# Linear-attention layer followed by routed top-two experts and a shared expert

A Trainium2 kernel in raw Bass, and a series of changes to it. Each change is traced through the code, then its result is given.

The kernel first walks over eight batches of 1024 tokens: the tensor, scalar and vector engines compute linear attention, a residual, a normalised row per token, the router and the shared expert, with results held in `keep`. The Pool engine scatters every token row twice, once per chosen expert, into `slots_dram`, using four `lane_out` semaphores in turn. The expert phase then runs 72 units of 256 rows: the sync engine loads weights and rows, the tensor engine does gate, up and down products in PSUM banks, and Pool scatters the results to `routed_dram`. A last stage loads each batch's pair of expert rows, adds them to the shared result, normalises in groups and stores the output. Each engine runs its own instruction stream, and counted semaphores alone order them.

## The inputs

The reference program's inputs, by name, type and shape:

~~~text
L0_attn_x: float32 [8, 1024, 128]
L0_attn_W_qkv: float32 [128, 384]
L0_attn_b_qkv: float32 [384]
L0_attn_W_proj: float32 [128, 128]
L0_attn_b_proj: float32 [128]
L0_ffn_ln_scale: float32 [128]
L0_ffn_ln_bias: float32 [128]
L0_ffn_gate_w: float32 [8, 128]
L0_ffn_Wg: float32 [8, 128, 256]
L0_ffn_Wu: float32 [8, 128, 256]
L0_ffn_Wd: float32 [8, 256, 128]
L0_ffn_sWg: float32 [128, 256]
L0_ffn_sWu: float32 [128, 256]
L0_ffn_sWd: float32 [256, 128]
~~~

## The kernel

This version passes the check below. Parts that the changes do not touch are left out, as marked.

~~~python
import concourse.bass as bass
from concourse import mybir
from contextlib import ExitStack
import math
P = 128
E = 128
B, S = 8, 1024
NT = S // P
HEADS, D = 16, 8
INTER = 256
IC = INTER // P
NE = 8
TOK = B * S
W = 2 * P
CAP = TOK + W
ROW = E + 16
UNITS = 2 * TOK // W + NE
SLOTS = NE * CAP + NE * W
PADS = 2 * (NE * W + NE * W)
TILES = 2
WSLOTS = 4
XDEEP = 4
SLOTS_C = 4
LANES = 4
C_ADD_AT = (9, 14)
C_GROUPS = ((0, 1, 8), (1, 2, 8), (3, 2, 8), (5, 2, 6), (7, 1, 4))
C_HELD = 3
QU = 8
GROUPS = UNITS // QU
HALF = QU // 2
HALVES = UNITS // HALF
YB = 4
FIRST = 5
WINDOW = 2
N1 = 32
N2 = UNITS - N1
J1 = N1 // QU
SEG = 3 * NE
FIRST_DONE = 48
SECOND_DONE = 64
LN_EPS = 1e-5
EPS = 1e-5
SHIFT = 17
WARM = 24
PHI_NEXT_AT = (20, 23)
PHI_1_AT = (5, 9, 13, 16, 20)
THIRD = 0.375
U_REST = 4
X_STATS_AT = (18, 19, 21, 23, 32, 33, 34, 35)
PHI_AT = (13, 16, 20, 22, 24, 26, 31)
WEIGHTS_AT = (3, 4, 5, 6, 7)
ROUTER_AT = tuple(range(47, 63))
PRODUCTS_AT = (44, 51, 62, 70)
SLOTS_AT = (63, 64, 65, 66)
RANK_AT = 4
FIRST_XNORM = 4
STAGES = 7
LATE = 2
STRAND = 6
SPLIT_STEP = 45
SEVENTH = B - 2
RANKS_OF = {5: SEVENTH, 21: B - 1}
T_AT = (14, 16)
LOGITS_AT = 18
COUNT_AT = 24
X_AHEAD = 3
SLOTS7_FROM = 5
MAIN_FROM = 5
ROUTER_FROM = 18
WEIGHTS_FROM = 21
SLOTS_FROM = 22
TABLE_FROM = 24
U_AFTER = 12
UT_AFTER = (14, 16)
EXP_AFTER = {4: SEVENTH, 20: B - 1}
SCATTER_AFTER = (4, 20)
MID = 8
PADS_AFTER = 27
TABLE1_AT = tuple(range(1, 36, 2))
C_LOAD_AT = (51, 53, 55, 57, 59)
C_FROM = 53
C_STRAND = 3
C_NORM_FROM = {0: 62, 1: 67}
C_NORM_STEP = 2
PACK_AT = 5
XNT_AT = 6
Q_AT = 6
XN_TILES = {1: range(0, 4), 2: range(4, 6), 4: range(6, 8)}
EXP_AT = 5
KEEP = 2 * NT * E + NT
def program(nc, x, w_qkv, b_qkv, w_proj, b_proj, ln_scale, ln_bias, gate_w, wg, wu, wd, swg, swu, swd, out):
    f32, f32r, bf16, i32 = mybir.dt.float32, mybir.dt.float32r, mybir.dt.bfloat16, mybir.dt.int32
    ALU, ACT, AX = mybir.AluOpType, mybir.ActivationFunctionType, mybir.AxisListType
# ... lines 94 to 96 left out
    wgu_dram = nc.dram_tensor("wgu_dram", (NE, P, 2 * INTER), f32, kind="Internal").ap()
    slots_dram = nc.dram_tensor("slots_dram", (SLOTS, ROW), f32, kind="Internal").ap()
    routed_dram = nc.dram_tensor("routed_dram", (2 * TOK + PADS, E), f32, kind="Internal").ap()
    routed_v = routed_dram[0:2 * TOK, :].rearrange("(b p t) f -> b p (t f)", b=B, p=P)
    ctx = ExitStack()
    with ctx:
        def sb(name, shape, dt=f32):
            return ctx.enter_context(nc.sbuf_tensor(name, shape, dt))
        def pb(name):
            return ctx.enter_context(nc.psum_tensor(name, [P, 512], f32))
        def sem(name):
            return ctx.enter_context(nc.semaphore(name))
# ... lines 109 to 263 left out
        dve_passed, pool_passed = sem("dve_passed"), sem("pool_passed")
        att_sb, pq_sb, pk_sb, kvm_sb = sem("att_sb"), sem("pq_sb"), sem("pk_sb"), sem("kvm_sb")
        x1_done = sem("x1_done")
        r_ready, oh_ready, slots_ready, rc_ready = sem("r_ready"), sem("oh_ready"), sem("slots_ready"), sem("rc_ready")
        hid_sb, yi_sb = sem("hid_sb"), sem("yi_sb")
        shid_sb = sem("shid_sb")
        pads_ready, table_ready = sem("pads_ready"), sem("table_ready")
        res_ready = sem("res_ready")
        lane_out = [sem("lane_out0"), sem("lane_out1"), sem("lane_out2"), sem("lane_out3")]
        pads_in = sem("pads_in")
        xb_in = [sem(f"xb_in{i}") for i in range(QU)]
        y_out = [[sem(f"y_out{i}_{t}") for t in range(TILES)] for i in range(YB)]
        stored = sem("stored")
        minus_set = sem("minus_set")
        pair_in = [sem(f"pair_in{i}") for i in range(SLOTS_C)]
        pair_sum, pair_read = sem("pair_sum"), sem("pair_read")
        count1 = sem("count1")
        def of(b, n, k=0):
            return b * n + k
        def is_int(b):
            return isinstance(b, int)
        def w_unit(i):
            return wgu[0][:, i % WSLOTS, :]
        def pair(b):
            places = [wgu[1][:, i * NE // 2:(i + 1) * NE // 2, :].rearrange("p e n -> p (e n)") for i in range(2)]
            places += [pad_rows[:, :, :].rearrange("p e n -> p (e n)")[:, 0:2 * NT * E], u_rows_[:, :, :, :].rearrange("p a t n -> p (a t n)")[:, 0:2 * NT * E]]
            return places[b % SLOTS_C].rearrange("p (t c n) -> p t c n", c=2, n=E)
        def late(b):
            return is_int(b) and b >= B - LATE
        def uT_at(b):
            return xnT if is_int(b) and b == B - 1 else uT
        def kept(b, a, z):
            return keep[:, ds(b, 1), a:z].rearrange("p b n -> p (b n)")
        def schedule(step):
            for s in range(B):
                step(s, s % 2)
        def u_bank(k, i):
            return bank_t[1 if is_int(k) and k == B - 1 else 1 - i]
        def kv_bank(f, i):
            return ring[(2 * (f % 2) + 2 + i) % 4] if i < 3 else bank_p[0]
        def attn_bank(s, i):
            return bank_p[i] if i < 2 else ring[(2 * (s % 2) + 2 + i) % 4]
        def x_bank(n):
            return bank_t[0 if n < N1 else n % 2]
        def y_bank(n):
            return bank_h[n % 2]
        def has(b):
            return not is_int(b) or 0 <= b < B
        block = ctx.enter_context(nc.Block())
        @block.sync
        def _(sp):
            def load_x(b):
                if b >= 2:
                    sp.wait_ge(x_loaded[b % 2], 16 * (b // 2))
                sp.dma_start(kept(b, 0, NT * E), x_v[b, :, :]).then_inc(x_loaded[b % 2], 16)
            load_x(0)
            sp.dma_start(wqkv[:, :], w_qkv).then_inc(w_loaded, 16)
            for i in range(3):
                sp.dma_start(bias3[i:i + 1, :], b_qkv.rearrange("(a n) -> a n", a=1)).then_inc(w_loaded, 16)
            sp.dma_start(gate_t[:, :], gate_w.rearrange("e f -> f e"), allow_slow_non_contiguous=True).then_inc(w_loaded, 16)
            sp.dma_start(ln_sc[:, :], ln_scale.rearrange("(f a) -> f a", a=1)).then_inc(w_loaded, 16)
            sp.dma_start(ln_bi[:, :], ln_bias.rearrange("(f a) -> f a", a=1)).then_inc(w_loaded, 16)
# ... lines 326 to 352 left out
            def load_weights(n):
                e = sp.value_load(unit_ei[0:1, n:n + 1], min_val=0, max_val=NE - 1)
                sp.dma_start(w_unit(n), wgu_dram[ds(e, 1), :, :].rearrange("e p n -> p (e n)")).then_inc(w_in[n % WSLOTS], 16)
            def load_unit(n):
                i = n % QU
                row = sp.value_load(unit_row[0:1, n:n + 1], min_val=0, max_val=SLOTS - W)
                sp.dma_start(xb[i // HALF][:, TILES * (i % HALF):TILES * (i % HALF) + TILES, :],
                             slots_dram[ds(row, W), :].rearrange("(p t) n -> p t n", t=TILES)).then_inc(xb_in[i], 16)
            def load_pads():
                sp.wait_ge(pads_ready, 1)
                for e in range(NE):
                    row = sp.value_load(pad_i[0:1, e:e + 1], min_val=0, max_val=NE * CAP - W)
                    sp.dma_start(slots_dram[ds(row, W), :].rearrange("(p t) n -> p (t n)", t=TILES),
                                 pad_rows[:, TILES * e:TILES * e + TILES, :].rearrange("p t n -> p (t n)")).then_inc(pads_in, 16)
            def load_pair(b):
                if b >= SLOTS_C:
                    sp.wait_ge(pair_read, b - SLOTS_C + 1)
                sp.dma_start(pair(b).rearrange("p t c n -> p (t c n)"), routed_v[b, :, :]).then_inc(pair_in[b % SLOTS_C], 16)
            def store(b):
                sp.wait_ge(res_ready, b + 1)
                sp.dma_start(out_v[b, :, :], kept(b, 0, NT * E)).then_inc(stored, 16)
            sp.wait_ge(table_ready, 1)
            sp.wait_ge(w_out, 32)
            for n in range(WSLOTS):
                load_weights(n)
            for lane in lane_out:
                sp.wait_ge(lane, 16 * (2 * NT // LANES) * FIRST)
            sp.wait_ge(xnT_ps, 2 * B)
            for n in range(HALF):
                load_unit(n)
            sp.wait_ge(sum_ps, B)
            for n in range(HALF, QU):
                load_unit(n)
            for n in range(UNITS - WSLOTS):
# ... lines 387 to 396 left out
                if n == N1 - 1:
                    sp.wait_ge(pads_in, 16 * NE)
                    for lane in lane_out:
                        sp.wait_ge(lane, 16 * (2 * NT // LANES) * B)
                    for i in range(QU):
                        load_unit(N1 + i)
                if n == C_LOAD_AT[0]:
                    for place in y_out:
                        for done in place:
                            sp.wait_ge(done, 16 * HALF * (FIRST_DONE // HALF // YB))
                if n in C_LOAD_AT:
                    load_pair(C_LOAD_AT.index(n))
            for place in y_out:
                for done in place:
                    sp.wait_ge(done, 16 * HALF * (SECOND_DONE // HALF // YB))
            for b in range(FIRST, B - 1):
                load_pair(b)
            for place in range(YB):
                for done in y_out[place]:
                    sp.wait_ge(done, 16 * HALF * len(range(place, HALVES, YB)))
            load_pair(B - 1)
            for b in range(B):
                store(b)
            sp.wait_ge(stored, 16 * B)
        @block.gpsimd
        def _(pool):
            g = nc.gpsimd
            n = [0]
            def link(ins):
                n[0] += 1
                ins.then_inc(setup, 1)
            link(g.memset(ident[:, :], 0.0))
            link(g.memset(ones[:, :], 1.0))
            link(g.memset(ones_bf[:, :], 1.0))
            link(g.memset(tri[:, :], 1.0))
            link(g.memset(head_mask[:, :], 1.0))
# ... lines 433 to 452 left out
            link(g.iota(unit_no[:, :], [[1, UNITS]], base=0, channel_multiplier=0, allow_small_or_imprecise_dtypes=True))
            pool.wait_ge(setup, n[0])
            link(g.affine_select(out=ident[:, :], in_=ident[:, :], compare_op=ALU.not_equal, fill=1.0, base=0, pattern=[[-1, P]], channel_multiplier=1))
            link(g.affine_select(out=tri[:, :], in_=tri[:, :], compare_op=ALU.is_gt, fill=0.0, base=0, pattern=[[1, P]], channel_multiplier=-1))
            link(g.affine_select(out=lower8[:, :, :], in_=lower8[:, :, :], compare_op=ALU.is_ge, fill=0.0, base=0, pattern=[[1, NE], [-1, NE]], channel_multiplier=0))
            link(g.affine_select(out=lower[:, :, :], in_=lower[:, :, :], compare_op=ALU.is_ge, fill=0.0, base=0, pattern=[[1, SEG], [-1, SEG]], channel_multiplier=0))
            link(g.affine_select(out=head_mask[:, :], in_=head_mask[:, :], compare_op=ALU.is_ge, fill=0.0, base=0, pattern=[[-D, HEADS]], channel_multiplier=1))
            pool.wait_ge(setup, n[0])
            g.affine_select(out=head_mask[:, :], in_=head_mask[:, :], compare_op=ALU.is_ge, fill=0.0, base=D - 1, pattern=[[D, HEADS]], channel_multiplier=-1).then_inc(consts, 1)
            pool.wait_ge(zero_rows, 2)
            link(g.iota(spare_rows[:, :, E:E + 1], [[2, TILES * NE], [0, 1]], base=2 * TOK + 2 * NE * W, channel_multiplier=2 * TILES * NE, allow_small_or_imprecise_dtypes=True))
            link(g.iota(pad_rows[:, :, E:E + 1], [[2 * P, TILES * NE], [0, 1]], base=2 * TOK, channel_multiplier=2, allow_small_or_imprecise_dtypes=True))
            pool.wait_ge(setup, n[0])
            pool.sem_inc(spares, 1)
            pool.wait_ge(ew_loaded, 16 * (4 + NE))
            def scatter(k, par):
                pool.wait_ge(slots_ready, k + 1)
                for i in range(2 * NT):
                    t, c = divmod(i, 2)
                    at = k * 2 * NT + i
                    if at >= WINDOW:
                        pool.wait_ge(lane_out[(at - WINDOW) % LANES], 16 * ((at - WINDOW) // LANES + 1))
                    g.indirect_dma_start(slots_dram, bass.IndirectOffsetOnAxis(ap=slot_i[par][:, c * NT + t:c * NT + t + 1], axis=0),
                                         u_row[par][:, t, :], None).then_inc(lane_out[i % LANES], 16)
            def scatter_y(n):
                h, k = n // HALF, n % HALF
                if k == 0:
                    pool.wait_ge(yi_sb, h + 1)
                for t in range(TILES):
                    pool.wait_ge(y_sb, TILES * n + t + 1)
                    at = TILES * k + t
                    g.indirect_dma_start(routed_dram, bass.IndirectOffsetOnAxis(ap=yi[:, h % (2 * YB), at:at + 1], axis=0), yb[h % YB][:, at, :], None).then_inc(y_out[h % YB][t], 16)
            for k in range(SEVENTH):
                scatter(k, k % 2)
# ... lines 487 to 495 left out
        def _(pe):
            mm = nc.tensor.matmul
            pe.wait_ge(consts, 1)
            def gate_sums():
                pe.wait_ge(setup_ps, 1)
                mm(bank_h[0][:, 0:NE], ones[:, :], gate_s[:, :], start=True, stop=True)
                mm(bank_h[0][:, NE:2 * NE], ln_bi_w[:, :], gate_t[:, :], start=True, stop=True).then_inc(setup_ps, 1)
            def attn(k):
                pe.wait_ge(kvm_sb, k + 1)
                pe.wait_ge(pq_sb, 2 * k + 2)
                pe.wait_ge(pk_sb, 4 * k + 4)
                for i in range(4):
# ... lines 508 to 515 left out
                    sums = bank[:, :].rearrange("p (h n) -> p h n", h=2)[:, :, E:E + HEADS]
                    mm(sums, ones_bf[:, 0:P], eps_z[:, :, :], start=False, stop=True).then_inc(attn_ps, 1)
            def transpose_xn(f):
                pe.wait_ge(xn_act, of(f, 1, 1))
# ... lines 520 to 535 left out
            def queries(f):
                for i in range(2):
                    pe.wait_ge(xnT_sb, of(f, 2, i + 1))
                    if not is_int(f) or f > 0:
                        pe.wait_ge(att_sb, of(f, 4, i - 1))
                    if f == 0:
                        mm(bank_p[i][:, :], wqkv[:, 0:E], xnT[:, i * 512:(i + 1) * 512], start=True, stop=False)
                        pe.wait_ge(bias_set, 1)
                        mm(bank_p[i][:, :], bias_bf[:, 0:E], ones_bf[:, :], start=False, stop=True).then_inc(q_ps, 1)
                    else:
                        mm(bank_p[i][:, :], bias_bf[:, 0:E], ones_bf[:, :], start=True, stop=False)
                        mm(bank_p[i][:, :], wqkv[:, 0:E], xnT[:, i * 512:(i + 1) * 512], start=False, stop=True).then_inc(q_ps, 1)
            def keys_values(f):
                if f == 1:
# ... lines 550 to 561 left out
            def key_sums(f):
                for t in range(NT):
                    if t % 2 == 0:
                        pe.wait_ge(pk_sb, of(f, 4, t // 2 + 1))
                    last = mm(bank_t[0][:, 0:E + 1], pk[:, t, :], v1[:, t, 0:E + 1], start=t == 0, stop=t == NT - 1)
                last.then_inc(sum_ps, 1)
            def shared(m, par, stage, tiles=range(4)):
                half = 1 if stage in (3, 5, 6) else 0
                H = m * 2 + half
                k = par * 2 + half
                first = is_int(m) and m == 0 and half == 0
                def gate_up(c, which):
                    bank = ring[(k + 2 * c + which) % 4]
                    last = mm(bank[:, :], swgu[:, which * INTER + c * P:which * INTER + (c + 1) * P], uT_at(m)[:, half * 512:(half + 1) * 512], start=True, stop=True)
                    last.then_inc(sup_ps if which else sgate_ps, 1)
                if first and stage == 0:
                    pe.wait_ge(setup_ps, 3)
                if stage in (0, 3):
                    pe.wait_ge(uT_sb, of(m, 2, half + 1))
                    if half:
                        pe.wait_ge(shid_sb, of(m, 4, 1))
                    gate_up(0, 0)
                if stage in (1, 3):
                    if half:
                        pe.wait_ge(ssilu, of(m, 4, 2))
                    gate_up(0, 1)
                if stage in (2, 5):
                    if stage == 2 and not late(m):
                        pe.wait_ge(att_sb, of(m, 4, 7))
                    gate_up(1, 0)
                    if stage == 2 and not late(m):
                        pe.wait_ge(att_sb, of(m, 4, 8))
                    if not first:
                        pe.wait_ge(sy_sb, of(m, 2, half))
                    gate_up(1, 1)
                if stage in (4, 6):
                    pe.wait_ge(shid_sb, of(m, 4, 2 * half + 2))
                    for t in tiles:
                        for c in range(IC):
                            last = mm(ring[k % 4][:, t * P:(t + 1) * P], hid_s[:, half, c, t * P:(t + 1) * P], swdn[:, c * E:(c + 1) * E], start=c == 0, stop=c == IC - 1)
                    if t == 3:
                        last.then_inc(sy_ps, 1)
            def transpose_u(k, par, uses):
                for i in uses:
                    pe.wait_ge(u_act if i else u_dve, of(k, 1, 1))
                    if i == 1 and has(k + 1):
                        pe.wait_ge(kvm_sb, of(k, 1, 2))
                    if i == 1 and k == B - 1:
                        pe.wait_ge(uT_sb, 2 * k + 1)
                    for t in range(4 * i, 4 * i + 4):
                        last = nc.tensor.transpose(u_bank(k, i)[:, (t % 4) * P:(t % 4 + 1) * P], u_row[par][:, t, 0:E], ident[:, :])
                    last.then_inc(uT_ps, 1)
            def logits(k):
                for t in range(NT):
                    if t % 4 == 0:
                        pe.wait_ge(uT_sb, of(k, 2, t // 4 + 1))
                    last = mm(bank_t[1][:, t * NE:(t + 1) * NE], uT_at(k)[:, t * P:(t + 1) * P], gate_c[:, :], start=True, stop=True)
                last.then_inc(logit_ps, 1)
            def ranks(m):
                pe.wait_ge(oh_ready, of(m, 1, 1))
                o = bank_t[1]
                if m in (FIRST, B - 1):
                    mm(o[:, 128:128 + NE], ones_bf[:, 0:P], total_bf[:, :], start=True, stop=True)
                oh = oh_bf[:, :, :].rearrange("p t e -> p (t e)")
                mm(o[:, 64:128], tri[:, :], oh, start=True, stop=False)
                for s in range(1, NT):
                    mm(o[:, 64 + s * NE:128], ones_bf[:, 0:P], oh[:, 0:(NT - s) * NE], start=False, stop=False)
                mm(o[:, 64:128], ones_bf[:, 0:P], total_bf[:, :].unsqueeze(1).to_broadcast([P, NT, NE]), start=False, stop=True).then_inc(rank_ps, 1)
            def step(s, par):
                m = s - 1
                if has(s):
                    key_sums(s)
                if has(m):
                    transpose_u(m, 1 - par, range(1))
# ... lines 636 to 653 left out
            def late_stages(m):
                for stage in range(STAGES):
                    shared(m, m % 2, stage)
            def last_batch(n):
# ... lines 658 to 665 left out
                if n == COUNT_AT:
                    pe.wait_ge(oh_ready, B + 1)
                    mm(bank_t[1][:, 128:128 + NE], ones_bf[:, 0:P], total_bf[:, :], start=True, stop=True).then_inc(cnt_ps, 1)
            for _ in range(WARM):
                mm(bank_h[1][:, 0:P], ident[:, :], ident[:, :], start=True, stop=True)
# ... lines 671 to 679 left out
            def load_pack(j):
                pe.reg_load(pack_reg, unit_pack[0:1, ds(j, 1)])
            def group_experts():
                at = {i: 3 * (i if i >= 0 else QU + 2 + i) for i in range(-2, QU)}
                number = pe.snap(pack_reg, min_val=0, max_val=(1 << 3 * (QU + 2)) - 1)
                return {i: ((number >> at[i]) & (NE - 1)).with_bounds(min_val=0, max_val=NE - 1) for i in at}
            def transpose_x(x_bank_, i, j):
                k = i % QU
                pe.wait_ge(xb_in[k], (j + i // QU) * 16 + 16)
                for t in range(TILES):
                    last = nc.tensor.transpose(x_bank_[:, t * P:(t + 1) * P], xb[k // HALF][:, TILES * (k % HALF) + t, 0:E], ident[:, :])
                last.then_inc(xbT_ps, 1)
            def gate_up(j, n_, i, first):
                pe.wait_ge(w_in[i % WSLOTS], j * (16 * QU // WSLOTS) + 16 * (i // WSLOTS) + 16)
                for bank, which, done, read in ((bank_g, 0, gate_ps, silu), (bank_p, 1, up_ps, hid_sb)):
                    if not first or i >= 2:
                        pe.wait_ge(read, n_ - 1)
                    for c in range(IC):
                        last = mm(bank[i % 2][:, c * W:(c + 1) * W], w_unit(i)[:, which * INTER + c * P:which * INTER + (c + 1) * P], xbT[:, i % XDEEP, :], start=True, stop=True)
                    last.then_inc(done, 1)
            def down(n_, i, e, first):
                if not first:
# ... lines 702 to 724 left out
            def drain(j, e):
                for i in (QU - 2, QU - 1):
                    n_ = j * QU + i
                    pe.wait_ge(hid_sb, n_ + 1)
                    down(n_, i, e[i], False)
            load_pack(0)
            pe.wait_ge(sy_sb, 2 * (B - LATE))
            pe.wait_ge(att_sb, 4 * B)
            pe.wait_ge(uT_sb, 2 * (B - 1))
            for n in range(X_AHEAD):
# ... lines 735 to 762 left out
        def _(act):
            A = nc.scalar.activation
            def xnT_of(f):
                for i in range(2):
                    act.wait_ge(xnT_ps, of(f, 2, i + 1))
                    A(xnT[:, i * 512:(i + 1) * 512], bank_t[i][:, :], ACT.Copy).then_inc(xnT_sb, 1)
            def exps_q(f):
                for i in range(2):
                    act.wait_ge(q_ps, of(f, 2, i + 1))
                    A(q_e[:, i, :], bank_p[i][:, :], ACT.Exp, bias=minus1[:, 0:1]).then_inc(q_exp, 1)
            def exps_kv(f):
                for i in range(4):
                    act.wait_ge(kv_ps, of(f, 4, i + 1))
                    o = kv_bank(f, i)[:, :].rearrange("p (h n) -> p h n", h=2)
                    A(v1[:, 2 * i:2 * i + 2, 0:E], o[:, :, E:2 * E], ACT.Copy)
                    A(k_e[:, i, :, :], o[:, :, 0:E], ACT.Exp, bias=minus1[:, 0:1]).then_inc(kv_exp, 1)
            def silu_of(n):
                act.wait_ge(gate_ps, n + 1)
                A(act_g[n % XDEEP], bank_g[n % 2][:, :], ACT.Silu).then_inc(silu, 1)
            def u_of(k, par):
                act.wait_ge(norm_done, of(k, 1, 3))
                for t in range(NT // 2, NT):
                    ins = A(u_row[par][:, t, 0:E], kept(k, t * E, (t + 1) * E), ACT.Identity, bias=nb_r[par][:, t:t + 1], scale=r_r[par][:, NT + t:NT + t + 1])
                ins.then_inc(u_act, 1)
            def xn_of(f, par, tiles):
                act.wait_ge(norm_done, of(f, 1, 1))
                for t in tiles:
                    ins = A(xn[:, t, 0:E], kept(f, t * E, (t + 1) * E), ACT.Identity, bias=nb_r[par][:, NT + t:NT + t + 1], scale=r_r[par][:, 2 * NT + t:2 * NT + t + 1])
                if t == (NT - 1 if f else NT // 2 - 1):
                    ins.then_inc(xn_act, 1)
            def router_exp(m):
                act.wait_ge(r_ready, of(m, 1, 1))
                A(r_exp[:, :, :], r_in[:, :, :], ACT.Exp).then_inc(r_done, 1)
            def uT_of(k, i):
                if i:
                    A(u_row[k % 2][:, :, E], tok2[:, k * NT:(k + 1) * NT], ACT.Copy)
                act.wait_ge(uT_ps, of(k, 2, i + 1))
                A(uT_at(k)[:, i * 512:(i + 1) * 512], u_bank(k, i)[:, :], ACT.Copy).then_inc(uT_sb, 1)
            def step(s, par):
# ... lines 802 to 811 left out
                for stage in range(STAGES):
# ... lines 813 to 820 left out
                    if own and stage == EXP_AT:
                        router_exp(k)
            def shared(m, par, stage):
                half = 1 if stage in (3, 5, 6) else 0
                k = par * 2 + half
# ... lines 826 to 831 left out
                if stage in (4, 6):
                    act.wait_ge(sy_ps, of(m, 2, half + 1))
                    A(kept(m, (NT + 4 * half) * E, (NT + 4 * half + 4) * E), ring[k % 4][:, :], ACT.Copy).then_inc(sy_sb, 1)
            def late_stages(m):
                for stage in range(STAGES):
                    shared(m, m % 2, stage)
            def last_batch(n):
                m = B - 1
                if n == U_AFTER:
                    u_of(m, m % 2)
                if n in UT_AFTER:
                    uT_of(m, UT_AFTER.index(n))
                if n in EXP_AFTER:
                    router_exp(EXP_AFTER[n])
# ... lines 846 to 854 left out
            def x_of(n):
                act.wait_ge(xbT_ps, n + 1)
                A(xbT[:, n % XDEEP, :], x_bank(n)[:, 0:W], ACT.Copy).then_inc(xbT_sb, 1)
            def y_of(n):
                h, k = n // HALF, n % HALF
                act.wait_ge(y_ps, n + 1)
                if k == 0:
                    if h >= YB:
                        for done in y_out[h % YB]:
                            act.wait_ge(done, 16 * HALF * (h // YB))
                    else:
                        act.wait_ge((sum_ps, attn_ps, setup_ps, x1_done)[h], (B, 4 * B, 3, B)[h])
                for t in range(TILES):
                    at = TILES * k + t
                    A(yb[h % YB][:, at, :], y_bank(n)[:, t * E:(t + 1) * E], ACT.Copy, scale=yw[:, h % (2 * YB), at:at + 1]).then_inc(y_sb, 1)
            def c_norm(g):
                first, batches, act_tiles = C_GROUPS[g]
                act.wait_ge(rc_ready, g + 1)
                for h in range(batches):
                    for t in range(act_tiles):
                        y = kept(first + h, (NT + t) * E, (NT + t + 1) * E)
                        at = slice(h * NT + t, h * NT + t + 1)
                        ins = A(y, y, ACT.Identity, bias=shift[:, g % 2, at], scale=r_c[:, g % 2, at])
                        if t == act_tiles - 1:
                            ins.then_inc(y_normed, 1)
                        yield
            def units(a, z):
# ... lines 882 to 914 left out
        def _(dv):
            v = nc.vector
            base, n = [0], [0]
            def inc(ins):
                n[0] += 1
                ins.then_inc(dve, 1)
                return n[0]
            def wait(k=None):
                dv.wait_ge(dve, base[0] + (n[0] if k is None else k))
            def link(ins):
                inc(ins)
                wait()
# ... lines 927 to 951 left out
            def tile_stats(src, st):
                for t in range(NT):
                    k = inc(v.bn_stats(st(t), src(t)))
                    if t < NT - 1:
                        yield
                return k
            def moments(st, mean2, sums, gap, var, eps, k):
                wait(k)
                inc(v.scalar_tensor_tensor(out=sums, in0=st[:, :, 2], scalar=eps, in1=st[:, :, 5], op0=ALU.add, op1=ALU.add))
# ... lines 961 to 1003 left out
            def phi(f):
# ... lines 1005 to 1016 left out
                v.tensor_tensor(kvm[:, 0:E].rearrange("p (h m) -> p h m", m=D), bank_t[0][:, 0:E].rearrange("p (h m) -> p h m", m=D),
                                head_mask[:, :].unsqueeze(2).to_broadcast([P, HEADS, D]), ALU.mult)
                v.tensor_scalar(kvm[:, E:E + HEADS], head_mask[:, :], bank_t[0][:, E:E + 1], None, ALU.mult).then_inc(kvm_sb, 1)
                yield
            def hidden(n):
                dv.wait_ge(silu, n + 1)
                dv.wait_ge(up_ps, n + 1)
                v.tensor_tensor(hid[:, n % XDEEP, :], act_g[n % XDEEP], bank_p[n % 2][:, :], ALU.mult).then_inc(hid_sb, 1)
            def products(m, par):
                for half in range(2):
                    for c in range(2):
                        count = of(m, 4, 2 * half + c + 1)
                        dv.wait_ge(ssilu, count)
                        dv.wait_ge(sup_ps, count)
                        if not (is_int(m) and m == 0):
                            dv.wait_ge(sy_ps, of(m, 2, half - 1))
                        v.tensor_tensor(hid_s[:, half, c, :], act_s[:, c, :], ring[(par * 2 + half + 2 * c + 1) % 4][:, :], ALU.mult).then_inc(shid_sb, 1)
                        yield
            def attention(f):
                for i in range(4):
# ... lines 1037 to 1041 left out
                    for h in range(2):
                        last = v.tensor_tensor(att[:, 2 * i + h, :].rearrange("p (h m) -> p h m", m=D), a[:, h, 0:E].rearrange("p (h m) -> p h m", m=D),
                                               zr[:, i % 2, h, :].unsqueeze(2).to_broadcast([P, HEADS, D]), ALU.mult)
                    last.then_inc(att_sb, 1)
                    yield
                dv.wait_ge(att_sb, of(f, 4, 4))
            def residual(k, par):
                x1 = kept(k, 0, NT * E).rearrange("p (t n) -> p t n", n=E)
# ... lines 1050 to 1059 left out
            def x_stats(g, par):
                dv.wait_ge(x_loaded[par], (g - par) * 8 + 16)
                dv.sem_inc(dve_passed, 1)
                yield from tile_stats(lambda t: kept(g, t * E, (t + 1) * E), lambda t: st_r[par][:, NT + t, :])
                yield
            def norms(k, g, par):
# ... lines 1066 to 1077 left out
                if k is not None and (not is_int(k) or k >= 2):
                    for lane in lane_out:
                        dv.wait_ge(lane, 16 * (2 * NT // LANES) * (k - 1))
                    dv.sem_inc(dve_passed, 1)
                v.scalar_tensor_tensor(out=nb_r[par][:, a:z], in0=mean_r[:, a:z], scalar=-0.5, in1=r_r[par][:, NT + a:NT + z], op0=ALU.mult, op1=ALU.mult).then_inc(norm_done, 1)
# ... lines 1083 to 1098 left out
            def att_norm(f):
                k = yield from tile_stats(lambda t: att[:, t, :], lambda t: st_a[:, t, :])
                yield from moments(st_a[:, :, :], mean_a[:, :], sum_a[:, :], gap_a[:, :], ve_a[:, :], E * LN_EPS, k)
                yield from rsqrt(r_a[:, :], ve_a[:, :], nt_a[:, :])
            def bc(a):
                return a.unsqueeze(2).to_broadcast([P, NT, NE])
            def per_e(a):
                return a.unsqueeze(1).to_broadcast([P, NT, NE])
# ... lines 1107 to 1156 left out
            def weights(m, par):
                dv.wait_ge(r_done, of(m, 1, 1))
                c = inc(v.tensor_reduce(esum[:, :], r_exp[:, :, 0:NE], AX.X, ALU.add))
                yield
                wait(c)
                c = inc(v.scalar_tensor_tensor(out=den[:, :], in0=esum[:, :], scalar=EPS, in1=r_exp[:, :, NE], op0=ALU.mult, op1=ALU.add))
                yield
                wait(c)
                c = inc(v.tensor_scalar(den[:, :], den[:, :], 1.0, None, ALU.add))
                yield
                wait(c)
                c = inc(v.reciprocal(u_row[par][:, :, E + 2], den[:, :]))
                yield
                wait(c)
                v.scalar_tensor_tensor(out=u_row[par][:, :, E + 3], in0=r_exp[:, :, NE], scalar=-1.0, in1=u_row[par][:, :, E + 2], op0=ALU.add, op1=ALU.mult).then_inc(slots_ready, 1)
                yield
            def slots(m, par):
                dv.wait_ge(rank_ps, of(m, 1, 1))
                wait(total_at[0])
                if m == FIRST:
                    v.tensor_copy(cnt[:, :], bank_t[1][:, 128:128 + NE]).then_inc(count1, 1)
                if m == B - 1:
                    inc(v.tensor_copy(cnt2[:, :], bank_t[1][:, 128:128 + NE]))
                v.tensor_tensor(pos[:, :, :], bank_t[1][:, 64:128].rearrange("p (t e) -> p t e", e=NE), per_e(region[:, :]), ALU.add).then_inc(rank_read, 1)
                c = inc(v.tensor_tensor(total[:, :], total[:, :], total_new[:, :], ALU.add))
                yield
# ... lines 1183 to 1194 left out
            def main(s, par):
                if has(s - 1):
                    yield from residual(s - 1, 1 - par)
                    yield from norms(s - 1, s + 1 if has(s + 1) else None, 1 - par)
                    yield from u_rows(s - 1, 1 - par)
                if has(s):
                    yield from attention(s)
                    yield from att_norm(s)
            def x_first(g, par):
                yield from x_stats(g, par)
                yield from norms(None, g, par)
                if g == 1:
                    yield from x_stats(g + 1, 1 - par)
            def nothing():
                return iter(())
# ... lines 1210 to 1324 left out
            def closing(m, tail):
                yield from slots(m, m % 2)
                for _ in tail:
                    yield
                dv.wait_ge(slots_ready, B)
                v.tensor_copy(total_bf[:, :], total[:, :]).then_inc(oh_ready, 1)
                yield
            def second_last(m):
                yield from slots(m, m % 2)
                yield from weights(m, m % 2)
            def some(strand, count):
                for _ in range(count):
                    next(strand)
                    yield
# ... lines 1339 to 1378 left out
            def tails(h):
# ... lines 1380 to 1383 left out
                if h >= 2 * YB:
                    for done in y_out[h % YB]:
                        dv.wait_ge(done, 16 * HALF * (h // YB - 1))
                own = unit_ef[:, h * HALF:(h + 1) * HALF].unsqueeze(2).to_broadcast([P, HALF, TILES])
                c = inc(v.tensor_tensor(other[:, place, :].rearrange("p (u t) -> p u t", t=TILES), x_[:, :, E + 1].rearrange("p (u t) -> p u t", t=TILES), own, ALU.not_equal))
# ... lines 1389 to 1399 left out
            def unit(n):
                if n % HALF == 0:
                    for _ in tails(n // HALF):
                        pass
                hidden(n)
            def c_sums(g):
                first, batches, _ = C_GROUPS[g]
                for b in range(first, first + batches):
                    dv.wait_ge(pair_in[b % SLOTS_C], 16 * (b // SLOTS_C + 1))
                    v.tensor_tensor(pair(b)[:, :, 0, :], pair(b)[:, :, 0, :], pair(b)[:, :, 1, :], ALU.add).then_inc(pair_sum, 1)
                    yield
                    dv.wait_ge(pair_sum, b + 1)
                    shared = kept(b, NT * E, 2 * NT * E).rearrange("p (t n) -> p t n", n=E)
                    v.tensor_tensor(shared, shared, pair(b)[:, :, 0, :], ALU.add).then_inc(pair_read, 1)
                    yield
                    dv.wait_ge(pair_read, b + 1)
                    for t in range(NT):
                        c_last[g % 2] = inc(v.bn_stats(st_of[g % 2][:, (b - first) * NT + t, :], kept(b, (NT + t) * E, (NT + t + 1) * E)))
                        if t % 2:
                            yield
            def c_scale(g):
                first, batches, _ = C_GROUPS[g]
                n_t = batches * NT
                r, z = r_c[:, g % 2, 0:n_t], shift[:, g % 2, 0:n_t]
                yield from moments(st_of[g % 2][:, 0:n_t, :], mean_r[:, 0:n_t], sum_r[:, 0:n_t], gap_r[:, 0:n_t], ve[:, 0:n_t], E * LN_EPS, c_last[g % 2])
                if g >= 2:
                    dv.wait_ge(y_normed, C_GROUPS[g - 1][0])
                yield from rsqrt(r, ve[:, 0:n_t], nt_[:, 0:n_t])
                c = inc(v.scalar_tensor_tensor(out=z, in0=mean_r[:, 0:n_t], scalar=-0.5, in1=r, op0=ALU.mult, op1=ALU.mult))
                yield
                wait(c)
                z = z.rearrange("p (b t) -> p b t", b=batches)
                v.tensor_tensor(z, keep[:, first:first + batches, 2 * NT * E:KEEP], z, ALU.add).then_inc(rc_ready, 1)
                yield
            def c_norm(g):
                first, batches, act_tiles = C_GROUPS[g]
                dv.wait_ge(rc_ready, g + 1)
                for h in range(batches):
                    for t in range(act_tiles, NT):
                        y = kept(first + h, (NT + t) * E, (NT + t + 1) * E)
                        at = slice(h * NT + t, h * NT + t + 1)
                        inc(v.tensor_scalar(y, y, r_c[:, g % 2, at], shift[:, g % 2, at], ALU.mult, ALU.add))
            def c_add(g, k):
                first, batches, _ = C_GROUPS[g]
                for b in range(first, first + batches):
                    wait(k)
                    dv.wait_ge(y_normed, b + 1)
                    v.tensor_tensor(kept(b, 0, NT * E), kept(b, 0, NT * E), kept(b, NT * E, 2 * NT * E), ALU.add).then_inc(res_ready, 1)
                    yield
            st_of = [st_c, st_r[0]]
            c_last = [0, 0]
            last_g = len(C_GROUPS) - 1
            def last_stage():
                yield from c_sums(0)
                for g in range(C_HELD):
                    sums = c_sums(g + 1) if g + 1 < C_HELD else iter(())
                    adds = c_add(0, n[0]) if g == C_HELD - 1 else iter(())
                    for i, _ in enumerate(c_scale(g)):
                        next(sums, None)
                        if i in C_ADD_AT:
                            next(adds, None)
                        yield
                    for strand in (adds, sums):
                        for _ in strand:
                            yield
                yield True
                sums = c_sums(C_HELD)
                for i, _ in enumerate(sums):
                    yield
                for g in range(1, C_HELD):
                    yield from c_add(g, n[0])
                for g in range(C_HELD, len(C_GROUPS)):
                    sums = c_sums(g + 1) if g < last_g else iter(())
                    for _ in c_scale(g):
                        next(sums, None)
                        yield
                    c_norm(g)
                    normed = n[0]
                    yield from sums
                    if g == last_g:
                        yield from c_add(g - 1, before)
                    before = normed
                yield from c_add(last_g, normed)
            m = B - 1
            tail = weights(m, m % 2)
            pieces = [(0, seventh, min(RANKS_OF)), (SLOTS7_FROM, second_last(SEVENTH), T_AT[0]), (MAIN_FROM, main(B, B % 2), T_AT[0]),
                      (ROUTER_FROM, router(m, m % 2), max(RANKS_OF)), (WEIGHTS_FROM, some(tail, 4), N1),
                      (SLOTS_FROM, closing(m, tail), COUNT_AT), (TABLE_FROM, table2(), PADS_AFTER)]
            dv.wait_ge(sy_ps, 2 * (B - LATE))
            def strand(n_):
                steps = STRAND
                while pieces and n_ >= pieces[0][0] and steps:
                    steps -= 1
                    if next(pieces[0][1], pieces) is pieces:
                        assert n_ < pieces[0][2]
                        pieces.pop(0)
# ... lines 1496 to 1517 left out
_INS = ['L0_attn_x', 'L0_attn_W_qkv', 'L0_attn_b_qkv', 'L0_attn_W_proj', 'L0_attn_b_proj', 'L0_ffn_ln_scale',
        'L0_ffn_ln_bias', 'L0_ffn_gate_w', 'L0_ffn_Wg', 'L0_ffn_Wu', 'L0_ffn_Wd', 'L0_ffn_sWg', 'L0_ffn_sWu', 'L0_ffn_sWd']
def kernel(**inputs):
# ... lines 1521 to 1526 left out
    for name in _INS:
        a = _np.ascontiguousarray(inputs[name])
        arrays[f"in_{name}"] = a
        args.append(nc.dram_tensor(f"in_{name}", a.shape, _mybir.dt.from_np(a.dtype), kind="ExternalInput").ap())
    args.append(nc.dram_tensor("out_dram", (B, S, E), _mybir.dt.float32, kind="ExternalOutput").ap())
# ... lines 1532 to 1535 left out
~~~

## The check

Each version is built for the chip and then run in the instruction-level simulator with its race detector on. The run must end, and the outputs must be finite and agree with the reference within bounds. A version can fail by a data race (a PSUM bank conflict among them), a semaphore race, a deadlock, NaN or inf, wrong values, a read of memory that it has not written, or a refusal by the build. The simulator fills memory that was never written with NaN and refuses most reads of bytes that still belong to an earlier tile.

## Change 1, to the kernel above

~~~diff
--- before.py
+++ after.py
@@ -470,7 +470,10 @@
                 for i in range(2 * NT):
                     t, c = divmod(i, 2)
                     at = k * 2 * NT + i
-                    if at >= WINDOW:
+                    if (i % LANES if k < FIRST else i) == 0 and at:
+                        for lane in lane_out:
+                            pool.wait_ge(lane, 16 * (at // LANES))
+                    if k >= FIRST and i >= WINDOW:
                         pool.wait_ge(lane_out[(at - WINDOW) % LANES], 16 * ((at - WINDOW) // LANES + 1))
                     g.indirect_dma_start(slots_dram, bass.IndirectOffsetOnAxis(ap=slot_i[par][:, c * NT + t:c * NT + t + 1], axis=0),
                                          u_row[par][:, t, :], None).then_inc(lane_out[i % LANES], 16)
~~~

For batches below FIRST, `scatter` now waits on all four `lane_out` semaphores before every fourth scatter, and from FIRST on it waits on all four at the start of a batch and keeps the two-deep window inside it. Two things are to be checked: whether no `lane_out` semaphore takes a second scatter before its first has landed, and whether scatters in flight together write disjoint rows of `slots_dram`.

A batch issues 2 * NT = 16 scatters on lanes `i % LANES`, so exactly `at // LANES` scatters precede a group start on each lane. For k below 5 the four waits for `16 * (at // LANES)` stand before i = 0, 4, 8 and 12, except at `at` = 0; at `at` = 20 every lane must show 80, five landed scatters. The next four scatters take one lane each. At k = 5 (6 and 7 alike, with higher counts), i = 0 waits for 320 on all lanes, i = 1 uses the idle lane 1, and i = 2 waits for 336 on lane 0, the landing of i = 0. Scatter i - 2 always follows the landing of i - 4, so no lane holds two.

A group of four is two tiles times two choices. In `ranks`, `tri` counts strictly earlier partitions, the `ones_bf` matmuls add earlier tiles, and `total_bf` adds earlier batches. Two tokens of one expert thus differ in rank, and `pos` adds that expert's `region`; a token's two choices are two experts. The rows in flight are disjoint.

Verdict: it passes the check.

Result: the version passed the check.

## Change 2, to the kernel above

~~~diff
--- before.py
+++ after.py
@@ -1,6 +1,7 @@
 import concourse.bass as bass
 from concourse import mybir
 from contextlib import ExitStack
+import itertools
 import math
 P = 128
 E = 128
@@ -23,6 +24,8 @@
 SLOTS_C = 4
 LANES = 4
 C_ADD_AT = (9, 14)
+C_HELD_ADD_AT = (5, 11)
+C_SCALE_ADD_AT = (3, 8)
 C_GROUPS = ((0, 1, 8), (1, 2, 8), (3, 2, 8), (5, 2, 6), (7, 1, 4))
 C_HELD = 3
 QU = 8
@@ -30,6 +33,7 @@
 HALF = QU // 2
 HALVES = UNITS // HALF
 YB = 4
+STORED_FIRST = 2
 FIRST = 5
 WINDOW = 2
 N1 = 32
@@ -276,6 +280,7 @@
         stored = sem("stored")
         minus_set = sem("minus_set")
         pair_in = [sem(f"pair_in{i}") for i in range(SLOTS_C)]
+        pair_in_2 = sem("pair_in_2")
         pair_sum, pair_read = sem("pair_sum"), sem("pair_read")
         count1 = sem("count1")
         def of(b, n, k=0):
@@ -368,9 +373,18 @@
                 if b >= SLOTS_C:
                     sp.wait_ge(pair_read, b - SLOTS_C + 1)
                 sp.dma_start(pair(b).rearrange("p t c n -> p (t c n)"), routed_v[b, :, :]).then_inc(pair_in[b % SLOTS_C], 16)
+            def load_last_pair():
+                sp.wait_ge(pair_read, B - SLOTS_C)
+                for done, at in ((pair_in[(B - 1) % SLOTS_C], slice(0, NT * E)), (pair_in_2, slice(NT * E, 2 * NT * E))):
+                    sp.dma_start(pair(B - 1).rearrange("p t c n -> p (t c n)")[:, at], routed_v[B - 1, :, at]).then_inc(done, 16)
             def store(b):
                 sp.wait_ge(res_ready, b + 1)
                 sp.dma_start(out_v[b, :, :], kept(b, 0, NT * E)).then_inc(stored, 16)
+            def store_last():
+                mid = NT // 2 * E
+                for i, (a, z) in enumerate(((mid, 2 * mid), (0, mid))):
+                    sp.wait_ge(res_ready, B + i)
+                    sp.dma_start(out_v[B - 1, :, a:z], kept(B - 1, a, z)).then_inc(stored, 16)
             sp.wait_ge(table_ready, 1)
             sp.wait_ge(w_out, 32)
             for n in range(WSLOTS):
@@ -411,13 +425,16 @@
                     sp.wait_ge(done, 16 * HALF * (SECOND_DONE // HALF // YB))
             for b in range(FIRST, B - 1):
                 load_pair(b)
+            for b in range(STORED_FIRST):
+                store(b)
             for place in range(YB):
                 for done in y_out[place]:
                     sp.wait_ge(done, 16 * HALF * len(range(place, HALVES, YB)))
-            load_pair(B - 1)
-            for b in range(B):
+            load_last_pair()
+            for b in range(STORED_FIRST, B - 1):
                 store(b)
-            sp.wait_ge(stored, 16 * B)
+            store_last()
+            sp.wait_ge(stored, 16 * (B + 1))
         @block.gpsimd
         def _(pool):
             g = nc.gpsimd
@@ -1417,6 +1434,18 @@
                         c_last[g % 2] = inc(v.bn_stats(st_of[g % 2][:, (b - first) * NT + t, :], kept(b, (NT + t) * E, (NT + t + 1) * E)))
                         if t % 2:
                             yield
+            def last_sums():
+                b, g = B - 1, last_g
+                shared = kept(b, NT * E, 2 * NT * E).rearrange("p (t n) -> p t n", n=E)
+                for h, done, count in ((0, pair_in[b % SLOTS_C], 16 * (b // SLOTS_C + 1)), (1, pair_in_2, 16)):
+                    at = slice(h * NT // 2, (h + 1) * NT // 2)
+                    dv.wait_ge(done, count)
+                    v.tensor_tensor(pair(b)[:, at, 0, :], pair(b)[:, at, 0, :], pair(b)[:, at, 1, :], ALU.add).then_inc(pair_sum, 1)
+                    dv.wait_ge(pair_sum, B + h)
+                    v.tensor_tensor(shared[:, at, :], shared[:, at, :], pair(b)[:, at, 0, :], ALU.add).then_inc(pair_read, 1)
+                    dv.wait_ge(pair_read, B + h)
+                    for t in range(h * NT // 2, (h + 1) * NT // 2):
+                        c_last[g % 2] = inc(v.bn_stats(st_of[g % 2][:, t, :], shared[:, t, :]))
             def c_scale(g):
                 first, batches, _ = C_GROUPS[g]
                 n_t = batches * NT
@@ -1463,23 +1492,32 @@
                         for _ in strand:
                             yield
                 yield True
-                sums = c_sums(C_HELD)
+                sums, adds = c_sums(C_HELD), itertools.chain(c_add(1, n[0]), c_add(2, n[0]))
                 for i, _ in enumerate(sums):
+                    if i in C_HELD_ADD_AT:
+                        next(adds)
                     yield
-                for g in range(1, C_HELD):
-                    yield from c_add(g, n[0])
-                for g in range(C_HELD, len(C_GROUPS)):
-                    sums = c_sums(g + 1) if g < last_g else iter(())
-                    for _ in c_scale(g):
-                        next(sums, None)
-                        yield
-                    c_norm(g)
-                    normed = n[0]
-                    yield from sums
-                    if g == last_g:
-                        yield from c_add(g - 1, before)
-                    before = normed
-                yield from c_add(last_g, normed)
+                for i, _ in enumerate(c_scale(C_HELD)):
+                    if i in C_SCALE_ADD_AT:
+                        next(adds)
+                    yield
+                for _ in adds:
+                    yield
+                c_norm(C_HELD)
+                adds = c_add(C_HELD, n[0])
+                last_sums()
+                for i, _ in enumerate(c_scale(last_g)):
+                    if i in C_SCALE_ADD_AT:
+                        next(adds)
+                c_norm(last_g)
+                normed, mid = n[0], NT // 2 * E
+                for a, z in ((mid, 2 * mid), (0, mid)):
+                    if a:
+                        wait(normed)
+                    else:
+                        dv.wait_ge(y_normed, B)
+                    v.tensor_tensor(kept(B - 1, a, z), kept(B - 1, a, z), kept(B - 1, NT * E + a, NT * E + z), ALU.add).then_inc(res_ready, 1)
+                yield
             m = B - 1
             tail = weights(m, m % 2)
             pieces = [(0, seventh, min(RANKS_OF)), (SLOTS7_FROM, second_last(SEVENTH), T_AT[0]), (MAIN_FROM, main(B, B % 2), T_AT[0]),
~~~

The final stage now loads, sums and stores the last batch in halves, issues two stores before the last pair load, and interleaves earlier `c_add` steps with other work. Two things are to be checked: whether each `res_ready` count awaited by `store` and `store_last` implies that the slice stored is final, and whether the stores ahead of `load_last_pair` wait on nothing that needs that load.

Each `c_add` step adds one to `res_ready`, in batch order: 0 before `yield True`, 1 and 2 at steps 5 and 11 of the twelve in `c_sums(C_HELD)`, 3 and 4 from the same chain, which `for _ in adds` empties, 5 and 6 at steps 3 and 8 of `c_scale(last_g)`, a generator whose length lies partly in lines left out. Groups 1 and 2 have eight ACT tiles, so the early `n[0]` omits no DVE normalisation. The upper half of batch 7 follows `wait(normed)`, covering DVE's tiles 4 to 7, and makes 8; the lower half follows `y_normed` 8, covering ACT's tiles 0 to 3, and makes 9. `store_last` awaits 8 for columns 512 to 1023 and 9 for 0 to 511. Every stored slice is final, and nine stores give 144.

`store(0)` and `store(1)` need counts 1 and 2. Batch 1's add follows the sums of batch 5, whose `load_pair` stands ahead of both stores. `last_sums`, the reader of `load_last_pair`, comes after those adds, and awaits `pair_in[3]` 32 and `pair_in_2` 16 before the respective halves. No circle forms.

Verdict: it passes the check.

Result: the version passed the check.

## Change 3, on top of change 1

~~~diff
--- before.py
+++ after.py
@@ -1,6 +1,7 @@
 import concourse.bass as bass
 from concourse import mybir
 from contextlib import ExitStack
+import itertools
 import math
 P = 128
 E = 128
@@ -23,6 +24,8 @@
 SLOTS_C = 4
 LANES = 4
 C_ADD_AT = (9, 14)
+C_HELD_ADD_AT = (5, 11)
+C_SCALE_ADD_AT = (3, 8)
 C_GROUPS = ((0, 1, 8), (1, 2, 8), (3, 2, 8), (5, 2, 6), (7, 1, 4))
 C_HELD = 3
 QU = 8
@@ -30,6 +33,7 @@
 HALF = QU // 2
 HALVES = UNITS // HALF
 YB = 4
+STORED_FIRST = 2
 FIRST = 5
 WINDOW = 2
 N1 = 32
@@ -276,6 +280,7 @@
         stored = sem("stored")
         minus_set = sem("minus_set")
         pair_in = [sem(f"pair_in{i}") for i in range(SLOTS_C)]
+        pair_in_2 = sem("pair_in_2")
         pair_sum, pair_read = sem("pair_sum"), sem("pair_read")
         count1 = sem("count1")
         def of(b, n, k=0):
@@ -368,9 +373,18 @@
                 if b >= SLOTS_C:
                     sp.wait_ge(pair_read, b - SLOTS_C + 1)
                 sp.dma_start(pair(b).rearrange("p t c n -> p (t c n)"), routed_v[b, :, :]).then_inc(pair_in[b % SLOTS_C], 16)
+            def load_last_pair():
+                sp.wait_ge(pair_read, B - SLOTS_C)
+                for done, at in ((pair_in[(B - 1) % SLOTS_C], slice(0, NT * E)), (pair_in_2, slice(NT * E, 2 * NT * E))):
+                    sp.dma_start(pair(B - 1).rearrange("p t c n -> p (t c n)")[:, at], routed_v[B - 1, :, at]).then_inc(done, 16)
             def store(b):
                 sp.wait_ge(res_ready, b + 1)
                 sp.dma_start(out_v[b, :, :], kept(b, 0, NT * E)).then_inc(stored, 16)
+            def store_last():
+                mid = NT // 2 * E
+                for i, (a, z) in enumerate(((mid, 2 * mid), (0, mid))):
+                    sp.wait_ge(res_ready, B + i)
+                    sp.dma_start(out_v[B - 1, :, a:z], kept(B - 1, a, z)).then_inc(stored, 16)
             sp.wait_ge(table_ready, 1)
             sp.wait_ge(w_out, 32)
             for n in range(WSLOTS):
@@ -411,13 +425,16 @@
                     sp.wait_ge(done, 16 * HALF * (SECOND_DONE // HALF // YB))
             for b in range(FIRST, B - 1):
                 load_pair(b)
+            for b in range(STORED_FIRST):
+                store(b)
             for place in range(YB):
                 for done in y_out[place]:
                     sp.wait_ge(done, 16 * HALF * len(range(place, HALVES, YB)))
-            load_pair(B - 1)
-            for b in range(B):
+            load_last_pair()
+            for b in range(STORED_FIRST, B - 1):
                 store(b)
-            sp.wait_ge(stored, 16 * B)
+            store_last()
+            sp.wait_ge(stored, 16 * (B + 1))
         @block.gpsimd
         def _(pool):
             g = nc.gpsimd
~~~

The sync engine's code now loads the last pair as two halves on two semaphores, issues two stores early and stores the last batch as two halves, while the vector code stays as it was. Two things are to be checked: whether `res_ready` reaches the B + 1 that `store_last` awaits, and whether `c_sums` reads `pair(B - 1)` only after both halves have landed.

The vector code's `c_add` increments `res_ready` once per batch, and the groups hold 1 + 2 + 2 + 2 + 1 = 8 batches. `store_last` awaits `B + i`, which is 8 and then 9. The count ends at 8, so SP would park before the second half store. That fault is not met first: `c_sums(last_g)` reads batch 7's pair before batch 7's add can run.

`pair(7)` is place 7 % 4 = 3, inside `u_rows_`. `load_last_pair` sends elements 0 to 1023 on `pair_in[3]` and 1024 to 2047 on `pair_in_2`. Batch 3 left 16 on `pair_in[3]`, so the first half alone makes 32. `c_sums` waits for 16 * (7 // 4 + 1) = 32 there, and its `tensor_tensor` then reads all eight tiles. Tiles 4 to 7 are the second half's bytes, and `c_sums` never awaits `pair_in_2`. The Trainium skill's page "DMA: Bandwidth & Descriptors" gives two DMAs of one queue no completion order. The add races with the second half's write and can sum batch 3's rows.

Verdict: it fails with a data race.

Result: the version failed with a data race.

~~~text
RaceCondition: Single-core race (core 0)
READ(u_rows) without proper synchronization with prior op WRITE(u_rows) that updates pair_in_2 to 16, but this READ only waited on pair_in_2 >= 0. The prior op is SDMA packets on HWDGE queue of SP (qSPDynamicHW) engines 0,1,2,3,4,5,6,7,8,9,10,11,12,13,14,15 (#195 on engine 0).
Prior Instruction I-2363 :  SP DMACopy out=[dt.float32@u_rows_set+1024:[[2304, 128], [1, 1024]]] in=[dt.float32@routed_dram_set+1836032:[[2048, 128], [1, 1024]]] queue=qSPDynamicHW mode=Copy oob_is_err=True cce_op=AluOpType.bypass single_packet=False ant_dge_precooked=True  update:S[pair_in_2]+=16
[cut]
~~~

## Change 4, to the kernel above

~~~diff
--- before.py
+++ after.py
@@ -586,11 +586,7 @@
                         pe.wait_ge(ssilu, of(m, 4, 2))
                     gate_up(0, 1)
                 if stage in (2, 5):
-                    if stage == 2 and not late(m):
-                        pe.wait_ge(att_sb, of(m, 4, 7))
                     gate_up(1, 0)
-                    if stage == 2 and not late(m):
-                        pe.wait_ge(att_sb, of(m, 4, 8))
                     if not first:
                         pe.wait_ge(sy_sb, of(m, 2, half))
                     gate_up(1, 1)
@@ -615,12 +611,14 @@
                 for t in range(NT):
                     if t % 4 == 0:
                         pe.wait_ge(uT_sb, of(k, 2, t // 4 + 1))
+                    if t == 0 and k == FIRST:
+                        mm(bank_t[1][:, 128:128 + NE], ones_bf[:, 0:P], total_bf[:, :], start=True, stop=True)
                     last = mm(bank_t[1][:, t * NE:(t + 1) * NE], uT_at(k)[:, t * P:(t + 1) * P], gate_c[:, :], start=True, stop=True)
                 last.then_inc(logit_ps, 1)
             def ranks(m):
                 pe.wait_ge(oh_ready, of(m, 1, 1))
                 o = bank_t[1]
-                if m in (FIRST, B - 1):
+                if m == B - 1:
                     mm(o[:, 128:128 + NE], ones_bf[:, 0:P], total_bf[:, :], start=True, stop=True)
                 oh = oh_bf[:, :, :].rearrange("p t e -> p (t e)")
                 mm(o[:, 64:128], tri[:, :], oh, start=True, stop=False)
~~~

The change removes the two `att_sb` waits from stage 2 of `shared` and moves the FIRST-batch matmul over `total_bf` from `ranks` into `logits`. Two things are to be checked: whether `attention` has finished reading the `ring` banks before `gate_up(1, 0)` and `gate_up(1, 1)` overwrite them, and whether the counts `slots` copies into `cnt` from `bank_t[1]` cover exactly the batches before FIRST.

For i of 2 and 3 `attn_bank(s, i)` is `ring[(2 * (s % 2) + 2 + i) % 4]`, so batch 1's `attention` reads ring[2] and ring[3]. Stage 2 of `shared` for batch 0 has k = 0: `gate_up(1, 0)` writes ring[(0 + 2 + 0) % 4] = ring[2], and `gate_up(1, 1)` writes ring[3]. Each `attention` step adds one to `att_sb` after its reads, so the deleted waits for 7 and 8 were batch 1's third and fourth steps. What remains in `shared` ahead of `gate_up(1, 0)` is stage 0's `setup_ps` 3 and `uT_sb` 1. The latter leads through `transpose_u` to batch 0's rows, which `main` handles in `u_rows` before `attention(1)`. PE's 512-column write and DVE's read of one bank are unordered. The Trainium skill's page "PSUM — Partial Sum Buffer" says that the hardware does not arbitrate this: it raises a collision error and corrupts reads.

The moved matmul runs only at `k == FIRST`, behind `uT_sb` 11 where `ranks` had `oh_ready` 6, so its read of `total_bf` no longer rests on that semaphore. Batch 0's stage 2 comes batches earlier, and its collision is met first.

Verdict: it fails with a data race.

Result: the version failed with a data race.

~~~text
PsumBankConflict: PSUM bank conflict (core 0): PE WRITE(bank_g1) and the earlier DVE READ(bank_g1) both use PSUM bank 5, partitions 0-31, and nothing orders them: the earlier instruction is DVE instruction #184 and engine PE is only synchronized with DVE instructions through #169. Two engines may not access one 2048-byte PSUM bank within the same 32-partition quadrant at the same time, reads included and whether or not their bytes overlap (here partitions 0-127 on DVE and 0-127 on PE): the bank is one single-ported RAM per partition and the hardware does not arbitrate. On trn2 the NEFF runs to completion and NRT reports TRAINIUM_NC_ERROR_TYPE_PSUM_COLLISION (NRT_EXEC_COMPLETED_WITH_ERR, code 1004), a colliding read can return corrupted data and a colliding Activation or DVE write is mostly dropped; measured for every pairing of a PE write, an Activation read or write and a DVE read or write in one block, clean across quadrants and across banks. Order the two with a semaphore wait, or put them on different banks. (neuron-cc's scheduler fences such pairs, in a pass concourse does not run; Tile serializes the accesses to each PSUM bank.)
[cut]
~~~
